# A change to a kernel

A Trainium2 kernel in raw Bass. Each change is traced through the code before it is run; then its result is given, and at the end why.

## The inputs

From the reference program:

~~~python
kernel_name = 'mk_xattn_ffn_d2_seqx_r8_7acc7f'
~~~

The reference program's inputs, by name, type and shape:

~~~text
x: float32 [8, 256, 128]
ctx_1024: float32 [8, 256, 128]
mask_Bx16xS2_ik1: int32 [8, 16, 256]
L0_xattn_Wq: float32 [128, 128]
L0_xattn_bq: float32 [128]
L0_xattn_Wk: float32 [128, 128]
L0_xattn_bk: float32 [128]
L0_xattn_Wv: float32 [128, 128]
L0_xattn_bv: float32 [128]
L0_ffn_W_router: float32 [128, 8]
L0_ffn_b_router: float32 [8]
L0_ffn_W1: float32 [8, 128, 512]
L0_ffn_b1: float32 [8, 512]
L0_ffn_W2: float32 [8, 512, 128]
L0_ffn_b2: float32 [8, 128]
L1_xattn_w_q: float32 [1024, 128]
L1_xattn_w_k: float32 [1024, 128]
L1_xattn_w_v: float32 [1024, 128]
L1_xattn_w_o: float32 [128, 1024]
L1_ffn_W_gate: float32 [128, 8]
L1_ffn_Wg: float32 [8, 128, 352]
L1_ffn_Wu: float32 [8, 128, 352]
L1_ffn_Wd: float32 [8, 352, 128]
~~~

## The kernel

This version passes the check below. Parts that the changes do not touch are left out, as marked.

~~~python
from contextlib import ExitStack
import numpy as np
import concourse.bass as bass
import concourse.mybir as mybir
from concourse.alu_op_type import AluOpType as ALU
F32, F32R, BF16 = mybir.dt.float32, mybir.dt.float32r, mybir.dt.bfloat16
I32, U32 = mybir.dt.int32, mybir.dt.uint32
ACT = mybir.ActivationFunctionType
AX = mybir.AxisListType.X
P = 128
B, S, D, H = 8, 256, 128, 16
QT = S // P
T = B * S
TT = T // P
# ... lines 15 to 17 left out
G = H // HB
M1 = H // 2
E, TOPK = 8, 2
F0, F1 = 512, 352
# ... lines 22 to 28 stand in the diff
NOWHERE = 5000
EPS = 1e-5
MASKED0 = float(2 ** 30)
MASKED1 = 1e30
# ... lines 33 to 37 left out
for _name, _w in (("ident", P), ("cq", 1), ("ck", 1), ("part1", 1), ("part2", 1), ("one8", E),
                  ("choice", E), ("region", E), ("lots", T // P), ("tile", NTILE), ("dest", TT * TOPK)):
# ... lines 40 to 76 left out
def program(nc, a, out):
    xs = [nc.dram_tensor(f"dispatch{n}", (ROWS, PAY), F32, kind="Internal").ap() for n in range(2)]
    yc = [nc.dram_tensor(f"results{n}", (TOPK * T, D), F32, kind="Internal").ap() for n in range(2)]
    with ExitStack() as ctx:
        def sb(name, shape, dt=F32):
            return ctx.enter_context(nc.sbuf_tensor(name, shape, dt))
        ps = ctx.enter_context(nc.psum_tensor("ps", [P, 8, 512], F32))
# ... lines 84 to 90 left out
        b1t = sb("b1t", [P, E, C0])
        stage = sb("stage", [P, 2, 1024])
        w_up = sb("w_up", [P, E * 2 * 2 * F1], F32R)
        w_dn = sb("w_dn", [P, E * C0 * D])
# ... lines 95 to 111 left out
        hot = sb("hot", [P, QT, TOPK, E], BF16)
# ... lines 113 to 116 left out
        dlt = sb("dlt", [P, TT])
        den = sb("den", [P, TT])
        hp = sb("hp", [P, QT, TOPK, E])
        sloti = sb("sloti", [P, 2, QT, TOPK], U32)
# ... lines 121 to 132 stand in the diff
        chib = sb("chib", [P, 2, S], F32R)
        ex = chib[:, :, :].rearrange("p r (l n) -> p r l n", l=2)
        dsti = sb("dsti", [P, 4], U32)
        mx1 = sb("mx1", [P, 2, 2, 3])
# ... lines 137 to 143 left out
        ident = cst("ident")
# ... lines 145 to 152 left out
        b2_bc = work[:, 12288:13312]
# ... lines 154 to 171 left out
        xt = work[:, 0:4 * PAY].rearrange("p (r n) -> p r n", r=4)
        he = work[:, 1024:2048].rearrange("p (r n) -> p r n", r=2)
        ht = work[:, 2048:3072].rearrange("p (r n) -> p r n", r=2)
        hb = work[:, 3072:4096].rearrange("p (r n) -> p r n", r=2)
        ye = work[:, 4096:4096 + 4 * D].rearrange("p (r n) -> p r n", r=4)
        sg = work[:, 5120:5120 + 2 * F1].rearrange("p (r n) -> p r n", r=2)
        yfin = work[:, 8192:12288].rearrange("p (c t d) -> p c t d", c=TOPK, t=TT)
        once = """consts_in bias_in xa_in xb_in wv_in wr_in wo_in b1_in b2_in mask_in
            st_in0 st_in1 wqk_in wqk_hi he_pad wqk_split wup_split st_split w2_in wd_in
            cb_ready mask_clear mask_ones mask_ready v0_clear v0_ready bias_chain bias_ready blank_set blank_ready slots_blank0 slots_blank1
            qk_chi v_evac a_psum a_max mt_psum qm_ready b_psum b_exp ot_psum o_rec o_mul mx_clear seen_set
            s_psum s_max s_nb s_exp s_rec s_norm pt_psum pt_evac v1_evac op_psum wl_hi wl_split up_in0 up_in1 up_hi up_lo fin_in0 fin_in1 fin_in2 fin_in3 fin_one fin_sum out_done
            passed_sp passed_ve passed_po ln0_stats rs0_ready ve_chain ve_root""".split()
        twice = dict(ctx_in0=64, ctx_in1=64, ctx_hi=B, ctx_split=B, ln_stats0=0, ln_stats1=4 * B, rs_chain0=0, rs_chain1=13 * (B - 1), rs_ready0=0, rs_ready1=B - 1, xn_ready=B, xt_psum=B, x_hi=B, x_split=B,
# ... lines 186 to 196 stand in the diff
        block = ctx.enter_context(nc.Block())
        def settle(eng):
            eng.sem_inc(s[{nc.sync: "passed_sp", nc.vector: "passed_ve"}.get(eng, "passed_po")], 1)
        def no(b):
            return 2 * b[0] + b[1]
        def par(b):
            return b[1] % 2
        def half(b):
            return b[0] + b[1] // 2
        def off(b, d):
            return (b[0], b[1] + d)
        def tno(t):
            return 4 * t[0] + t[1]
        def tq(t):
            return t[0] + t[1] // 4
        def pipeline(prologue, body, epilogue):
            prologue()
            for k in range(B):
                body((0, k), k < B - 1, k > 0)
            epilogue((0, B - 1))
        def pieces(b):
            q0 = {0: 0, 5: 4, 6: 8, 7: 12}.get(no(b)) if isinstance(b[0], int) else None
            return [] if q0 is None else list(range(q0, q0 + 4))
        def piece_parts(q):
            return stage[:, q % 2, 0:F1], w_up[:, 2 * q * F1:(2 * q + 1) * F1], w_up[:, (2 * q + 1) * F1:(2 * q + 2) * F1]
# ... lines 222 to 249 stand in the diff
            sp.dma_start(cf[:, :], a["cf"]).then_inc(s["consts_in"], 16)
            sp.dma_start(brow, a["brow"].to_broadcast([3, NB])).then_inc(s["bias_in"], 16)
            sp.dma_start(ct[:, 0, :], a["ctxT"][:, 0:S]).then_inc(s["ctx_in0"], 16)
# ... lines 253 to 255 left out
            sp.dma_start(x_sb[:, 4:TT, :], a["x"][4 * P:T, :].rearrange("(t p) d -> p t d", p=P)).then_inc(s["xb_in"], 16)
            sp.dma_start(wr[:, 0, :], a["wr0"]).then_inc(s["wr_in"], 16)
            sp.dma_start(wr[:, 1, :], a["wr1"]).then_inc(s["wr_in"], 16)
            sp.dma_start(b1t[:, :, :], a["b1t"]).then_inc(s["b1_in"], 16)
            sp.dma_start(b2_bc[:, :], a["b2"].to_broadcast([P, E * D])).then_inc(s["b2_in"], 16)
            sp.dma_start(wo1[:, :, :], a["wo1"]).then_inc(s["wo_in"], 16)
            sp.wait_ge(s["blank_ready"], 1)
            for l in range(2):
                sp.dma_start(xs[l][ROWS - P:ROWS, :], blank[:, :]).then_inc(s[f"slots_blank{l}"], 16)
            sp.dma_start(w_dn[:, :], a["w2"]).then_inc(s["w2_in"], 16)
# ... lines 266 to 269 left out
            for k in range(2, B):
                context(0, (0, k))
            def tiles(l):
                sp.wait_ge(*after(l, "ends_ready", 1))
                for e in range(E):
                    row = sp.value_load(ends_i[0:1, l, e:e + 1], min_val=e * REGION, max_val=e * REGION + T)
                    sp.dma_start(xs[l][bass.ds(row, P), :], blank[:, :]).then_inc(s[f"slots_blank{l}"], 16)
                sp.wait_ge(s[f"slots_blank{l}"], 16 * (1 + E))
# ... lines 278 to 300 stand in the diff
                results(0, (0, k))
                sp.dma_start(ct[:, k, :], a["ctxT"][:, k * S:(k + 1) * S]).then_inc(s[f"ctx_in{k}"], 16)
            sp.dma_start(w_dn[:, 0:E * C1 * D], a["wd"]).then_inc(s["wd_in"], 16)
            for k in range(2, B):
                sp.wait_ge(*after(0, "comb", k - 1))
# ... lines 306 to 309 left out
            for q in range(4):
                for ch in range(TOPK):
# ... lines 312 to 314 left out
        def _(pe):
            m = ps[:, 7, :]
            def transpose_x(l, c, free):
# ... lines 318 to 320 left out
                for t in range(QT):
                    tr = pe.transpose(m[:, t * P:(t + 1) * P], xn[:, par(c), t, :], ident)
                tr.then_inc(s["xt_psum"], 1)
            def project0(c, u):
# ... lines 325 to 336 left out
                for gi in range(2):
# ... lines 338 to 341 left out
                    mm = pe.matmul(o, sel[:, g * P:(g + 1) * P], maskb[:, no(c), :], start=False, stop=True)
                mm.then_inc(s["qk_psum"], 1)
            def values0(c):
                pe.wait_ge(*after(0, "qk_ready", 4 * no(c) + 3))
                for t in range(QT):
                    o = ps[:, 4, t * P:(t + 1) * P]
                    pe.matmul(o, ct[:, par(c), t * P:(t + 1) * P], wv0[:, :], start=True, stop=False)
                    mm = pe.matmul(o, cstb("ones"), cstb("bv"), start=False, stop=True)
                mm.then_inc(s["v_psum"], 1)
# ... lines 351 to 375 left out
            def transpose_max(c, gp):
                pe.wait_ge(s["a_max"], H * no(c) + 8 * gp + 8)
                for t in range(QT):
                    tr = pe.transpose(m[:, t * P:(t + 1) * P], mx0[:, gp, t, :], ident)
                tr.then_inc(s["mt_psum"], 1)
            def mix0(b, g):
# ... lines 382 to 388 left out
                for t in range(QT):
                    for j in range(HB):
                        h = HB * g + j
                        mm = pe.matmul(ps[32 * j:32 * j + 32, 6, (g % 2) * S:(g % 2 + 1) * S], v0[:, par(b), t, h, :],
# ... lines 393 to 395 left out
            def untranspose0(b):
                pe.wait_ge(*after(0, "pv_evac", 2 * no(b) + 2))
                for t in range(QT):
                    for g in range(G):
                        tr = pe.transpose(ps[:, 6 + t, g * P:(g + 1) * P], ot0[:, par(b), g, t * P:(t + 1) * P], ident)
                tr.then_inc(s["ot_psum"], 1)
            def transpose_t2(l, b, free):
# ... lines 403 to 405 left out
                for t in range(QT):
                    tr = pe.transpose(m[:, t * P:(t + 1) * P], pay[:, par(b), t, 0, 0:D], ident)
                tr.then_inc(s["t2_psum"], 1)
            def logits(l, b, free):
# ... lines 410 to 412 left out
                for t in range(QT):
                    o = m[:, t * E:(t + 1) * E]
                    mm = pe.matmul(o, xnt[:, t * P:(t + 1) * P], wr[:, l, :], start=True, stop=bool(l))
                    if l == 0:
                        mm = pe.matmul(o, cstb("ones"), cstb("br"), start=False, stop=True)
                mm.then_inc(s["lg_psum"], 1)
            def prefix(l, b, free):
# ... lines 420 to 430 left out
                mm = pe.matmul(m[:, E:QT * E], ones, hots[:, 0, :], start=False, stop=True, skip_group_check=True)
                if last:
                    o = m[:, QT * E:(QT + 1) * E]
                    pe.matmul(o, ones, seen[:, par(b), :], start=False, stop=False, skip_group_check=True)
                    for t in range(QT):
                        mm = pe.matmul(o, ones, hots[:, t, :], start=False, stop=(t == QT - 1), skip_group_check=True)
                mm.then_inc(s["pfx_psum"], 1)
            pe.wait_ge(s["consts_in"], 16)
            def body0(b):
                c, c2, d = off(b, 1), off(b, 2), off(b, -1)
                for n in range(H):
# ... lines 442 to 449 left out
                    if n == 2 and ahead(b, -1):
                        if ahead(b, 0):
                            pe.wait_ge(s["qm_ready"], 2 * no(b) + 2)
                        else:
                            pe.wait_ge(*after(0, "hp_done", no(d)))
# ... lines 455 to 488 left out
            batches(body0)
            def experts(l):
                pe.wait_ge(*after(l, "table_ready", 1))
# ... lines 492 to 537 stand in the diff
                if u == 0:
                    pe.wait_ge(*after(1, "x_split", no(c) + 1))
                if u == 4:
                    pe.wait_ge(*after(1, "ctx_split", no(c) + 1))
                for k in range(2):
                    for n, (i, j) in enumerate(((0, 0), (1, 0), (0, 1))):
                        mm = pe.matmul(ps[:, bank, k * S:(k + 1) * S], w1p[:, w, i, (mm_ + k) * P:(mm_ + k + 1) * P],
                                       hl[:, par(c), w, j, :], start=(n == 0), stop=(n == 2))
                mm.then_inc(s["qk_psum"], 1)
# ... lines 547 to 550 left out
            def values1(c, n, free, bank=7):
                t, hf = divmod(n, 2)
                pe.wait_ge(*free)
                for k, (i, j) in enumerate(((0, 0), (1, 0), (0, 1))):
                    mm = pe.matmul(ps[:, bank, :], hl[:, par(c), 1, i, t * P:(t + 1) * P], w1p[:, 2, j, hf * 512:(hf + 1) * 512],
                                   start=(k == 0), stop=(k == 2))
                mm.then_inc(s["v_psum"], 1)
# ... lines 558 to 575 left out
            def turn1(b, pp, first):
# ... lines 577 to 580 left out
                for e in range(2):
                    for k in range(3):
                        tr = pe.transpose(ps[:, 4 + e, k * P:(k + 1) * P], p1[:, pp % 2, e, k * P:(k + 1) * P], ident)
                tr.then_inc(s["pt_psum"], 1)
            def mix1(b, pp, first):
# ... lines 586 to 591 left out
                c0 = (pp % 2) * S
# ... lines 593 to 595 left out
                for e in range(2):
                    mm = pe.matmul(ps[64 * e:64 * e + 64, 6, c0 + P:c0 + S],
                                   v1[:, par(b), 1, (2 * pp + e) * DK1:(2 * pp + e + 1) * DK1],
                                   pt1[:, pp % 2, e, S:3 * P], start=False, stop=True, skip_group_check=True)
                mm.then_inc(s["pv_psum"], 1)
            def output1(b, free):
                pe.wait_ge(*free)
                pe.wait_ge(*after(1, "pv_evac", 4 * no(b) + 4))
                for t in range(QT):
                    for k in range(M1):
                        mm = pe.matmul(m[:, t * P:(t + 1) * P], ot1[:, k, t * P:(t + 1) * P], wo1[:, k, :],
# ... lines 607 to 680 left out
        def _(act):
# ... lines 682 to 684 left out
            def x_high(l, c):
                act.wait_ge(*after(l, "xt_psum", no(c) + 1))
                act.activation(hl[:, par(c), 0, 0, :], m[:, 0:S], ACT.Copy).then_inc(s["x_hi"], 1)
# ... lines 688 to 693 left out
            def values_out0(c):
# ... lines 695 to 697 left out
                act.activation(v0[:, par(c), :, :, 0:DK0], ps[:, 4, 0:S].rearrange("p (t h n) -> p t h n", t=QT, h=H),
                               ACT.Copy).then_inc(s["v_evac"], 1)
# ... lines 700 to 704 left out
            def take_out0(b, hf):
                act.wait_ge(*after(0, "pv_psum", 4 * no(b) + 2 * hf + 2))
                act.activation(ot0[:, par(b), 2 * hf:2 * hf + 2, :], ps[:, 6, :].rearrange("p (g n) -> p g n", g=2),
                               ACT.Copy).then_inc(s["pv_evac"], 1)
            def t2_out(l, b):
                act.wait_ge(*after(l, "t2_psum", no(b) + 1))
                act.activation(xnt[:, :], m[:, 0:S], ACT.Copy).then_inc(s["t2_evac"], 1)
# ... lines 712 to 715 left out
            act.activation(wqk[:, :, 0, :], stage[:, 0, :].rearrange("p (w n) -> p w n", w=2), ACT.Copy).then_inc(s["wqk_hi"], 1)
            act.wait_ge(s["mask_in"], 16)
            act.wait_ge(s["mask_clear"], 1)
            act.activation(maskb[0:H, :, :], maskraw, ACT.Copy).then_inc(s["mask_ready"], 1)
# ... lines 720 to 739 left out
            x_high(0, (0, 0))
            low_base((0, 0), 0)
            low_base((0, 0), 1)
# ... lines 743 to 766 stand in the diff
            experts(0)
            def qk_out(c, u, bank=7):
                act.wait_ge(*after(1, "qk_psum", 8 * no(c) + u + 1))
                dst = (kt1 if u // 4 else qt1)[:, par(c), 2 * (u % 4):2 * (u % 4) + 2, :]
                act.activation(dst, ps[:, bank, :].rearrange("p (k n) -> p k n", k=2), ACT.Copy).then_inc(s["qk_ready"], 1)
            def v_out(c, n, bank=7):
                t, hf = divmod(n, 2)
                act.wait_ge(*after(1, "v_psum", 4 * no(c) + n + 1))
                act.activation(v1[:, par(c), t, hf * 512:(hf + 1) * 512], ps[:, bank, :], ACT.Copy).then_inc(s["v1_evac"], 1)
            def load_piece(q):
                if q:
                    act.wait_ge(s["wl_split"] if q == 1 else s["up_lo"], 3 if q == 1 else q - 1)
                act.dma_start(stage[:, q % 2, 0:F1], a["wgu"][:, q * F1:(q + 1) * F1]).then_inc(s[f"up_in{q % 2}"], 16)
            act.wait_ge(s["wl_split"], 3)
            load_piece(0)
            def exps1(b, pp, first):
# ... lines 783 to 787 left out
                for e in range(2):
                    bk = ps[:, 2 * (pp % 2) + e, :]
                    for t, cols in ((0, slice(0, P)), (1, slice(P, 3 * P))):
                        ac = act.activation(p1[:, pp % 2, e, cols], bk[:, cols], ACT.Exp, scale=SC1,
                                            bias=nb1[:, pp % 2, e, t:t + 1], accum_out=rs1[:, pp % 2, e, t:t + 1])
                ac.then_inc(s["s_exp"], 1)
            def take_out1(b, k, first=False):
# ... lines 795 to 797 left out
                act.activation(ot1[:, 2 * k:2 * k + 2, :], ps[:, 6, :].rearrange("p (k n) -> p k n", k=2),
                               ACT.Copy).then_inc(s["pv_evac"], 1)
# ... lines 800 to 849 left out
        def _(ve):
# ... lines 851 to 938 left out
            def choose(l, b, parts=range(4)):
# ... lines 940 to 954 left out
                if 3 in parts:
                    ve.wait_ge(*after(l, "hot_done", n + 1))
                    need(ve, *after(l, "seen_done", 2 * n))
                    ve.tensor_tensor(hots[:, :, :], hot[:, :, 0, :], hot[:, :, 1, :], ALU.add).then_inc(s["hots_done"], 1)
            def weight_gap(l):
                ve.wait_ge(*after(l, "top_done", 2 * B))
                ve.tensor_tensor(dlt[:, :], top[:, :, 1], top[:, :, 0], ALU.subtract).then_inc(s["diff_done"], 1)
            def weigh(l):
                w = wts[:, l, :, :]
                ve.wait_ge(*after(l, "exp_done", 1))
                ve.tensor_scalar(den[:, :], edl[:, :], 1.0, None, ALU.add).then_inc(s["wts_den"], 1)
# ... lines 966 to 968 left out
                ve.tensor_tensor(w[:, :, 1], edl[:, :], w[:, :, 0], ALU.mult).then_inc(s["wts_done"], 1)
                ve.wait_ge(*after(l, "wts_done", 1))
            def place(l, b):
# ... lines 972 to 974 left out
                ve.tensor_tensor(hp[:, :, :, :], hot[:, :, :, :], pos[:, :, None, :].broadcast_to([P, QT, TOPK, E]),
                                 ALU.mult).then_inc(s["hp_done"], 1)
                ve.wait_ge(*after(l, "hp_done", n + 1))
                with nc.allow_low_precision(reason="slots are whole numbers"):
                    ve.tensor_reduce(sloti[:, par(b), :, :], hp[:, :, :, :], AX, ALU.add).then_inc(s["slot_ready"], 1)
            def table(l):
                k = 0
                def link(op):
                    nonlocal k
                    k += 1
                    op.then_inc(s["table"], 1)
                    ve.wait_ge(*after(l, "table", k))
                one = slice(0, 1)
                total = m[one, QT * E:(QT + 1) * E]
                ve.tensor_copy(ends_i[:, l, :], total).then_inc(s["ends_ready"], 1)
                link(ve.tensor_tensor(cnt[:, :], total, cst("region")[one, :], ALU.subtract))
                link(ve.tensor_tensor(lots[:, :, :], cnt[:, :, None].broadcast_to([1, E, T // P]),
                                      cst("lots")[one, None, :].broadcast_to([1, E, T // P]), ALU.is_gt))
                link(ve.tensor_reduce(ntl[:, :], lots[:, :, :], AX, ALU.add))
                link(ve.tensor_tensor_scan(ends[:, :], cst("one8")[one, :], ntl[:, :], 0.0, ALU.mult, ALU.add))
                link(ve.tensor_tensor(past[:, :, :], cst("tile")[one, :, None].broadcast_to([1, NTILE, E]),
                                      ends[:, None, :].broadcast_to([1, NTILE, E]), ALU.is_ge))
                link(ve.tensor_reduce(which[:, :], past[:, :, :], AX, ALU.add))
                link(ve.tensor_tensor(pastn[:, :, :], past[:, :, :], ntl[:, None, :].broadcast_to([1, NTILE, E]), ALU.mult))
                link(ve.tensor_reduce(before[:, :], pastn[:, :, :], AX, ALU.add))
                link(ve.tensor_tensor(before[:, :], cst("tile")[one, :], before[:, :], ALU.subtract))
                link(ve.tensor_scalar(before[:, :], before[:, :], float(P), None, ALU.mult))
                link(ve.scalar_tensor_tensor(out=before[:, :], in0=which[:, :], scalar=float(REGION), in1=before[:, :],
# ... lines 1003 to 1010 stand in the diff
                        link(ve.scalar_tensor_tensor(out=packf[:, :], in0=part, scalar=float(8 ** j), in1=packf[:, :],
                                                     op0=ALU.mult, op1=ALU.add))
                ve.tensor_copy(tile_e[:, l, :], packf[:, :]).then_inc(s["table_ready"], 1)
                ve.wait_ge(*after(l, "table_ready", 1))
            def split_bias(cols):
                x, h, o = brow[:, cols], browh[:, cols], brow_out[:, cols]
                link(ve.tensor_copy(h, x))
                link(ve.scalar_tensor_tensor(out=x, in0=h, scalar=cst("part1")[split3, :], in1=x, op0=ALU.mult, op1=ALU.add))
                link(ve.tensor_copy(h, x))
                ve.scalar_tensor_tensor(out=o, in0=h, scalar=cst("part2")[split3, :], in1=x, op0=ALU.mult,
                                        op1=ALU.add).then_inc(s["bias_ready"], 1)
# ... lines 1022 to 1062 left out
            ve.memset(whichp[:, :], 0.0).then_inc(s["mx_clear"], 1)
# ... lines 1064 to 1067 left out
            for part in range(2):
                for k in range(4):
                    stats0(k, part)
                ve.wait_ge(s["ln0_stats"], 4 * (part + 1))
# ... lines 1072 to 1077 left out
            ve.tensor_tensor(wqk[:, :, 1, :], stage[:, 0, :].rearrange("p (w n) -> p w n", w=2), wqk[:, :, 0, :],
                             ALU.subtract).then_inc(s["wqk_split"], 1)
# ... lines 1080 to 1096 left out
            batches(body0)
            def experts(l):
                if l == 0:
                    ve.wait_ge(s["b1_in"], 16)
# ... lines 1101 to 1141 stand in the diff
            experts(0)
            def combine(l, c):
                ve.wait_ge(*after(l, f"y_in{par(c)}", 32 * (half(c) + 1)))
                for ch in range(TOPK):
                    for t in range(QT):
                        w = wts[:, l, QT * no(c) + t, ch:ch + 1]
                        op = ve.scalar_tensor_tensor(out=tokens(c, t), in0=ybuf[:, par(c), ch, t, :], scalar=w,
                                                     in1=tokens(c, t), op0=ALU.mult, op1=ALU.add)
                    if ch == 0:
                        op.then_inc(s["comb_one"], 1)
                        ve.wait_ge(*after(l, "comb_one", no(c) + 1))
                op.then_inc(s["comb"], 1)
                ve.wait_ge(*after(l, "comb", no(c) + 1))
# ... lines 1155 to 1157 left out
            def row_max1(b, pp, first):
# ... lines 1159 to 1168 left out
                ve.tensor_scalar(nb1[:, r, :, :], mx1[:, r, :, 0:2], -SC1, None, ALU.mult).then_inc(s["s_nb"], 1)
# ... lines 1170 to 1182 left out
            def attend1(b):
                ve.wait_ge(s["op_psum"], no(b) + 1)
                for t in range(QT):
                    ve.tensor_tensor(tokens(b, t), tokens(b, t), m[:, t * P:(t + 1) * P], ALU.add).then_inc(s["x_add"], 1)
# ... lines 1187 to 1255 left out
        def _(po):
# ... lines 1257 to 1320 left out
            po.tensor_scalar(seen[:, 0, :], cst("region"), 1.0 / P, None, ALU.mult).then_inc(s["seen_set"], 1)
            context_split(0, (0, 1))
            norm_in0((0, 1))
            had = [0, 0]
# ... lines 1325 to 1327 left out
            def split_piece(src, n, q, more):
                if more:
                    load(q + 1, src, n)
                po.wait_ge(s[f"st_in{q % 2}"], 16 * had[q % 2])
# ... lines 1332 to 1335 left out
                po.tensor_tensor(lo, st, hi, ALU.subtract).then_inc(s["wup_split"], 1)
# ... lines 1337 to 1345 left out
            def send(l, b):
                po.wait_ge(*after(l, "pay_dest", 2 * no(b) + 2))
                po.wait_ge(*after(l, "pay_copy", no(b) + 1))
                po.wait_ge(*after(l, "slot_ready", no(b) + 1))
                for t in range(QT):
                    for ch in range(TOPK):
                        po.indirect_dma_start(xs[l], bass.IndirectOffsetOnAxis(ap=sloti[:, par(b), t, ch:ch + 1], axis=0),
                                              pay[:, par(b), t, ch, :], None, bounds_check=ROWS - 1,
                                              oob_is_err=False).then_inc(s[f"sent{par(b)}"], 16)
# ... lines 1355 to 1358 left out
            def body0(b):
# ... lines 1360 to 1375 left out
                if ahead(b, -1):
                    count_seen(0, off(b, -1))
                    send(0, off(b, -1))
                if no(b) == B - 1:
                    for w in range(2):
                        po.dma_start(stage[:, w, :], a["w1p"][:, w * 1024:(w + 1) * 1024]).then_inc(s[f"st_in{w}"], 16)
                        had[w] += 1
            po.wait_ge(s["slots_blank0"], 16)
# ... lines 1384 to 1409 stand in the diff
                n = 8 * no(b) + pp
                r = pp % 2
                po.wait_ge(s["s_rec"], n + 1)
                po.tensor_tensor(p1[:, r, :, 0:P], p1[:, r, :, 0:P], rc1[:, r, :, 0:1].broadcast_to([P, 2, P]), ALU.mult)
                po.tensor_tensor(p1[:, r, :, P:3 * P], p1[:, r, :, P:3 * P], rc1[:, r, :, 1:2].broadcast_to([P, 2, 2 * P]),
                                 ALU.mult).then_inc(s["s_norm"], 1)
            def body1(b, more, behind):
                for pp in range(M1):
                    norm1(b, pp)
                    if pp == 2 and more:
                        inverse_root(1, off(b, 2), 0)
# ... lines 1421 to 1434 left out
            po.tensor_scalar(seen[:, 0, :], cst("region"), 1.0 / P, None, ALU.mult).then_inc(s["seen_set"], 1)
# ... lines 1436 to 1490 left out
~~~

## The check

Each version is built for the chip and then run in the instruction-level simulator with its race detector on. The run must end, and the outputs must be finite and agree with the reference within bounds. A version can fail by a data race, a semaphore race, a deadlock, NaN or inf, wrong values, a read of memory that it has not written, or a refusal by the build. The simulator fills memory that was never written with NaN and refuses most reads of bytes that still belong to an earlier tile.

## Change 1, to the kernel above

~~~diff
--- before.py
+++ after.py
@@ -22,7 +22,8 @@
 C0 = F0 // P
 C1 = -(-F1 // P)
 FP1 = C1 * P
-NTILE = 40
+NTILE = 39
+WORDS = -(-NTILE // 4)
 REGION = T + P
 ROWS = E * REGION + P
 PAY = D + 1
@@ -121,12 +122,12 @@
         cnt = sb("cnt", [1, E])
         ntl = sb("ntl", [1, E])
         ends = sb("ends", [1, E])
-        whichp = sb("whichp", [1, NTILE + 8])
-        which = whichp[:, 3:3 + NTILE]
-        packf = sb("packf", [1, NTILE // 4 + 1])
+        whichp = sb("whichp", [1, 4 * WORDS])
+        which = whichp[:, 0:NTILE]
+        packf = sb("packf", [1, WORDS])
         before = sb("before", [1, NTILE])
         ends_i = sb("ends_i", [1, 2, E], I32)
-        tile_e = sb("tile_e", [1, 2, NTILE // 4 + 1], I32)
+        tile_e = sb("tile_e", [1, 2, WORDS], I32)
         tile_row = sb("tile_row", [1, 2, NTILE], I32)
         rec0 = sb("rec0", [P, QT, H])
         att0 = sb("att0", [P, QT, H, DK0])
@@ -186,11 +187,11 @@
                      qk_psum=4 * B, qk_ready=4 * B, v_psum=B, pv_psum=4 * B, pv_evac=2 * B, x_add=B,
                      pay_ready=B, pay_dest=2 * B, pay_copy=B, t2_psum=B, t2_evac=B, lg_psum=B, top_done=2 * B, idx_done=2 * B,
                      hot_done=B, hots_done=B, seen_done=2 * (B - 1), diff_done=1, exp_done=1, wts_den=1, wts_one=1, wts_done=1, pfx_psum=B,
-                     hp_done=B, slot_ready=B, sent0=256, sent1=256, table=19, table_ready=1, ends_ready=1,
+                     hp_done=B, slot_ready=B, sent0=256, sent1=256, table=17, table_ready=1, ends_ready=1,
                      e_x=NTILE, e_xhi=NTILE, e_xlo=NTILE, e_h=NTILE, e_hs=0, e_hcopy=NTILE, e_ht=NTILE,
-                     e_htev=NTILE, e_y=NTILE, e_yev=NTILE, e_dst=NTILE, comb_one=B, comb=B, y_in0=128, y_in1=128)
+                     e_htev=2 * NTILE, e_y=NTILE, e_yev=NTILE, e_dst=NTILE, comb_one=B, comb=B, y_in0=128, y_in1=128)
         for k in range(4):
-            twice.update({f"xe_in{k}": 4 * NTILE, f"es_out{k}": 4 * NTILE})
+            twice.update({f"xe_in{k}": 16 * len(range(k, NTILE, 4)), f"es_out{k}": 16 * len(range(k, NTILE, 4))})
         s = {n: ctx.enter_context(nc.semaphore(n)) for n in [*once, *twice]}
         def after(l, name, count):
             return s[name], count + l * twice[name]
@@ -222,28 +223,15 @@
         def ahead(b, d):
             return not isinstance(b[0], int) or 0 <= no(b) + d < B
         def need(eng, sem, count):
-            if not (isinstance(count, int) and count <= 0):
+            if count > 0:
                 eng.wait_ge(sem, count)
         def batches(body):
             for k in range(-1, B + 1):
                 body((0, k))
-        def steps(eng, step, begin=lambda i: None):
-            table = begin(0)
-            for k in range(4):
-                step((0, k), k, table)
-            with eng.Fori(1, NTILE // 4) as i:
-                table = begin(i)
-                for k in range(4):
-                    step((i, k), 4, table)
-            table = begin(NTILE // 4)
-            for k in range(3):
-                step((0, NTILE + k), NTILE + k, table)
-        def experts_of(eng, l, i):
-            return eng.value_load(tile_e[0:1, l, bass.ds(i, 1)], min_val=0, max_val=8 ** 6 - 1)
-        def expert(table, t, d):
-            return (table >> (3 * (t[1] % 4 - d + 3))) & 7
-        def live(known, d):
-            return known - d >= 0 and (known < NTILE or known - d < NTILE)
+        def word_of(eng, l, t):
+            return eng.value_load(tile_e[0:1, l, t // 4:t // 4 + 1], min_val=0, max_val=8 ** 4 - 1)
+        def expert(word, t):
+            return (word >> (3 * (t % 4))) & 7
         @block.sync
         def _(sp):
             sp.dma_start(x_sb[:, 0:4, :], a["x"][0:4 * P, :].rearrange("(t p) d -> p t d", p=P)).then_inc(s["xa_in"], 16)
@@ -278,23 +266,20 @@
                 sp.wait_ge(*after(l, "table_ready", 1))
                 sp.wait_ge(*after(l, "sent0", 16 * QT * TOPK * B // 2))
                 sp.wait_ge(*after(l, "sent1", 16 * QT * TOPK * B // 2))
-                for k in range(4):
-                    row = sp.value_load(tile_row[0:1, l, k:k + 1], min_val=0, max_val=ROWS - P)
+                for t in range(NTILE):
+                    k = t % 4
+                    if t >= 4:
+                        sp.wait_ge(*after(l, "e_x", t - 3))
+                        sp.wait_ge(*after(l, "e_dst", t - 3))
+                    row = sp.value_load(tile_row[0:1, l, t:t + 1], min_val=0, max_val=ROWS - P)
                     sp.dma_start(xt[:, k, :], xs[l][bass.ds(row, P), :]).then_inc(s[f"xe_in{k}"], 16)
-                with sp.Fori(1, NTILE // 4) as i:
-                    for k in range(4):
-                        sp.wait_ge(*after(l, "e_x", 4 * i + k - 3))
-                        sp.wait_ge(*after(l, "e_dst", 4 * i + k - 3))
-                        settle(sp)
-                        row = sp.value_load(tile_row[0:1, l, bass.ds(4 * i + k, 1)], min_val=0, max_val=ROWS - P)
-                        sp.dma_start(xt[:, k, :], xs[l][bass.ds(row, P), :]).then_inc(s[f"xe_in{k}"], 16)
             def results(l, c):
                 for ch in range(TOPK):
                     src = yc[l][ch * T + no(c) * S:ch * T + (no(c) + 1) * S, :].rearrange("(t p) d -> p t d", p=P)
                     sp.dma_start(ybuf[:, par(c), ch, :, :], src).then_inc(s[f"y_in{par(c)}"], 16)
             def all_out(l):
                 for k in range(4):
-                    sp.wait_ge(*after(l, f"es_out{k}", 16 * (NTILE // 4)))
+                    sp.wait_ge(*after(l, f"es_out{k}", 16 * len(range(k, NTILE, 4))))
             tiles(0)
             all_out(0)
             for k in range(2):
@@ -492,46 +477,47 @@
                 pe.wait_ge(s["up_lo" if l else "wup_split"], 2 * E if l else E)
                 pe.wait_ge(s["wd_in" if l else "w2_in"], 16)
                 pe.wait_ge(*after(l, "hp_done", B))
-                if l == 1:
+                if l:
                     pe.wait_ge(s["he_pad"], 1)
                 cc, ff = (C1, F1) if l else (C0, F0)
-                def step(t, known, table):
-                    e_up = expert(table, t, 1) if live(known, 1) else None
-                    e_dn = expert(table, t, 3) if live(known, 3) else None
-                    if live(known, 0):
-                        pe.wait_ge(*after(l, f"xe_in{t[1] % 4}", 16 * (tq(t) + 1)))
-                        if known:
-                            pe.wait_ge(*after(l, "e_xlo", tno(t)))
-                        pe.transpose(ps[:, 0, 0:P], xt[:, t[1] % 4, 0:D], ident).then_inc(s["e_x"], 1)
-                    if live(known, 1):
-                        u = off(t, -1)
-                        pe.wait_ge(*after(l, "e_xlo", tno(u) + 1))
-                        if known > 2:
-                            pe.wait_ge(*after(l, "e_hcopy", tno(u) - 1))
+                e = []
+                for t in range(NTILE + 3):
+                    if t < NTILE:
+                        if t % 4 == 0:
+                            word = word_of(pe, l, t)
+                        e.append(expert(word, t))
+                        pe.wait_ge(*after(l, f"xe_in{t % 4}", 16 * (t // 4 + 1)))
+                        if t:
+                            pe.wait_ge(*after(l, "e_xlo", t))
+                        pe.transpose(ps[:, 0, 0:P], xt[:, t % 4, 0:D], ident).then_inc(s["e_x"], 1)
+                    u = t - 1
+                    if 0 <= u < NTILE:
+                        pe.wait_ge(*after(l, "e_xlo", u + 1))
+                        if u >= 2:
+                            pe.wait_ge(*after(l, "e_hcopy", u - 1))
                         for half_ in range(2 if l else 1):
-                            bk = 1 + 2 * par(u) + half_ if l else 1 + par(u)
+                            bank = 1 + 2 * (u % 2) + half_ if l else 1 + u % 2
                             for n, (i, j) in enumerate(((0, 0), (1, 0), (0, 1))):
-                                w = w_up[:, bass.ds(e_up * (ff * (4 if l else 2)) + (2 * half_ + j) * ff, ff)]
-                                mm = pe.matmul(ps[:, bk, 0:ff], ex[:, par(u), i, :], w, start=(n == 0), stop=(n == 2))
+                                w = w_up[:, bass.ds(e[u] * (ff * (4 if l else 2)) + (2 * half_ + j) * ff, ff)]
+                                mm = pe.matmul(ps[:, bank, 0:ff], ex[:, u % 2, i, :], w, start=(n == 0), stop=(n == 2))
                         mm.then_inc(s["e_h"], 1)
-                    if live(known, 2):
-                        u = off(t, -2)
-                        pe.wait_ge(*after(l, "e_hcopy", tno(u) + 1))
-                        if known > 3:
-                            pe.wait_ge(*after(l, "e_htev", tno(u) - 1))
+                    u = t - 2
+                    if 0 <= u < NTILE:
+                        pe.wait_ge(*after(l, "e_hcopy", u + 1))
+                        if u >= 2:
+                            pe.wait_ge(*after(l, "e_htev", (u - 1) * (1 if l else 2)))
                         for k in range(cc):
-                            tr = pe.transpose(ps[:, 5 + par(u), k * P:(k + 1) * P], he[:, par(u), k * P:(k + 1) * P], ident)
+                            tr = pe.transpose(ps[:, 5 + u % 2, k * P:(k + 1) * P], he[:, u % 2, k * P:(k + 1) * P], ident)
                         tr.then_inc(s["e_ht"], 1)
-                    if live(known, 3):
-                        u = off(t, -3)
-                        pe.wait_ge(*after(l, "e_htev", tno(u) + 1))
-                        if known > 3:
-                            pe.wait_ge(*after(l, "e_yev", tno(u)))
+                    u = t - 3
+                    if u >= 0:
+                        pe.wait_ge(*after(l, "e_htev", (u + 1) * (1 if l else 2)))
+                        if u:
+                            pe.wait_ge(*after(l, "e_yev", u))
                         for k in range(cc):
-                            mm = pe.matmul(ps[:, 7, 0:D], ht[:, par(u), k * P:(k + 1) * P],
-                                           w_dn[:, bass.ds(e_dn * (cc * D) + k * D, D)], start=(k == 0), stop=(k == cc - 1))
+                            mm = pe.matmul(ps[:, 7, 0:D], ht[:, u % 2, k * P:(k + 1) * P],
+                                           w_dn[:, bass.ds(e[u] * (cc * D) + k * D, D)], start=(k == 0), stop=(k == cc - 1))
                         mm.then_inc(s["e_y"], 1)
-                steps(pe, step, lambda i: experts_of(pe, l, i))
             experts(0)
             def project1(c, u, bank=7):
                 w, mm_ = u // 4, 2 * (u % 4)
@@ -743,24 +729,38 @@
             batches(body0)
             weight_exp(0)
             def experts(l):
-                def step(t, known, table):
-                    if live(known, 0):
-                        act.wait_ge(*after(l, "e_x", tno(t) + 1))
-                        if known > 1:
-                            act.wait_ge(*after(l, "e_h", tno(t) - 1))
-                        act.activation(ex[:, par(t), 0, :], ps[:, 0, 0:P], ACT.Copy).then_inc(s["e_xhi"], 1)
-                    if live(known, 1):
-                        u = off(t, -1)
-                        act.wait_ge(*after(l, "e_h", tno(u) + 1))
+                if l == 0:
+                    act.wait_ge(s["b1_in"], 16)
+                    act.wait_ge(*after(l, "table_ready", 1))
+                e = []
+                for t in range(NTILE + 3):
+                    if t < NTILE:
                         if l == 0:
-                            if known > 2:
-                                act.wait_ge(*after(l, "e_ht", tno(u) - 1))
-                            act.activation(he[:, par(u), :], ps[:, 1 + par(u), :], ACT.Copy).then_inc(s["e_hcopy"], 1)
+                            if t % 4 == 0:
+                                word = word_of(act, l, t)
+                            e.append(expert(word, t))
+                        act.wait_ge(*after(l, "e_x", t + 1))
+                        if t >= 2:
+                            act.wait_ge(*after(l, "e_h", t - 1))
+                        act.activation(ex[:, t % 2, 0, :], ps[:, 0, 0:P], ACT.Copy).then_inc(s["e_xhi"], 1)
+                    u = t - 1
+                    if 0 <= u < NTILE:
+                        act.wait_ge(*after(l, "e_h", u + 1))
+                        if l == 0:
+                            if u >= 2:
+                                act.wait_ge(*after(l, "e_ht", u - 1))
+                            act.activation(he[:, u % 2, :], ps[:, 1 + u % 2, :], ACT.Copy).then_inc(s["e_hcopy"], 1)
                         else:
-                            if known > 2:
-                                act.wait_ge(*after(l, "e_hcopy", tno(u) - 1))
-                            act.activation(sg[:, par(u), :], ps[:, 1 + 2 * par(u), 0:F1], ACT.Silu).then_inc(s["e_hs"], 1)
-                steps(act, step)
+                            if u >= 2:
+                                act.wait_ge(*after(l, "e_hcopy", u - 1))
+                            act.activation(sg[:, u % 2, :], ps[:, 1 + 2 * (u % 2), 0:F1], ACT.Silu).then_inc(s["e_hs"], 1)
+                    u = t - 2
+                    if l == 0 and 0 <= u < NTILE:
+                        act.wait_ge(*after(l, "e_ht", u + 1))
+                        if u >= 2:
+                            act.wait_ge(*after(l, "e_y", u - 1))
+                        act.activation(ht[:, u % 2, 3 * P:4 * P], ps[:, 5 + u % 2, 3 * P:4 * P], ACT.Relu,
+                                       bias=b1t[:, bass.ds(e[u], 1), 3]).then_inc(s["e_htev"], 1)
             for w in range(3):
                 act.wait_ge(s[f"st_in{w % 2}"], 16 * (E // 2 + 1 + w // 2))
                 act.activation(w1p[:, w, 0, :], stage[:, w % 2, :], ACT.Copy).then_inc(s["wl_hi"], 1)
@@ -1003,8 +1003,8 @@
                                              op0=ALU.mult, op1=ALU.add))
                 link(ve.tensor_scalar(tile_row[:, l, :], before[:, :], float(E * REGION), None, ALU.min))
                 link(ve.tensor_scalar(which[:, :], which[:, :], float(E - 1), None, ALU.min))
-                for j in range(6):
-                    part = whichp[:, j:j + 4 * (NTILE // 4) + 1:4]
+                for j in range(4):
+                    part = whichp[:, j:j + 4 * WORDS - 3:4]
                     if j == 0:
                         link(ve.tensor_copy(packf[:, :], part))
                     else:
@@ -1101,41 +1101,45 @@
                     ve.wait_ge(s["b2_in"], 16)
                 else:
                     ve.memset(he[:, :, F1:FP1], 0.0).then_inc(s["he_pad"], 1)
-                def step(t, known, table):
-                    e2 = expert(table, t, 2) if l == 0 and live(known, 2) else None
-                    e3 = expert(table, t, 3) if l == 0 and live(known, 3) else None
-                    if live(known, 0):
-                        ve.wait_ge(*after(l, "e_xhi", tno(t) + 1))
-                        ve.tensor_tensor(ex[:, par(t), 1, :], ps[:, 0, 0:P], ex[:, par(t), 0, :], ALU.subtract).then_inc(s["e_xlo"], 1)
-                    if l == 1 and live(known, 1):
-                        u = off(t, -1)
-                        ve.wait_ge(*after(l, "e_hs", tno(u) + 1))
-                        if known > 2:
-                            ve.wait_ge(*after(l, "e_ht", tno(u) - 1))
-                        ve.tensor_tensor(he[:, par(u), 0:F1], sg[:, par(u), :], ps[:, 2 + 2 * par(u), 0:F1], ALU.mult).then_inc(s["e_hcopy"], 1)
-                    if live(known, 2):
-                        u = off(t, -2)
-                        ve.wait_ge(*after(l, "e_ht", tno(u) + 1))
-                        if known > 3:
-                            ve.wait_ge(*after(l, "e_y", tno(u) - 1))
+                e = []
+                for t in range(NTILE + 3):
+                    if t < NTILE:
                         if l == 0:
-                            for k in range(C0):
-                                b1 = b1t[:, bass.ds(e2, 1), k]
-                                op = ve.tensor_scalar(ht[:, par(u), k * P:(k + 1) * P], ps[:, 5 + par(u), k * P:(k + 1) * P],
-                                                      b1, 0.0, ALU.add, ALU.max)
-                            op.then_inc(s["e_htev"], 1)
+                            if t % 4 == 0:
+                                word = word_of(ve, l, t)
+                            e.append(expert(word, t))
+                        ve.wait_ge(*after(l, "e_xhi", t + 1))
+                        ve.tensor_tensor(ex[:, t % 2, 1, :], ps[:, 0, 0:P], ex[:, t % 2, 0, :],
+                                         ALU.subtract).then_inc(s["e_xlo"], 1)
+                    u = t - 1
+                    if l and 0 <= u < NTILE:
+                        ve.wait_ge(*after(l, "e_hs", u + 1))
+                        if u >= 2:
+                            ve.wait_ge(*after(l, "e_ht", u - 1))
+                        ve.tensor_tensor(he[:, u % 2, 0:F1], sg[:, u % 2, :], ps[:, 2 + 2 * (u % 2), 0:F1],
+                                         ALU.mult).then_inc(s["e_hcopy"], 1)
+                    u = t - 2
+                    if 0 <= u < NTILE:
+                        ve.wait_ge(*after(l, "e_ht", u + 1))
+                        if u >= 2:
+                            ve.wait_ge(*after(l, "e_y", u - 1))
+                        if l == 0:
+                            for k in range(C0 - 1):
+                                op = ve.tensor_scalar(ht[:, u % 2, k * P:(k + 1) * P], ps[:, 5 + u % 2, k * P:(k + 1) * P],
+                                                      b1t[:, bass.ds(e[u], 1), k], 0.0, ALU.add, ALU.max)
                         else:
-                            ve.tensor_copy(ht[:, par(u), 0:FP1], ps[:, 5 + par(u), 0:FP1]).then_inc(s["e_htev"], 1)
-                    if live(known, 3):
-                        u = off(t, -3)
-                        ve.wait_ge(*after(l, "e_y", tno(u) + 1))
-                        if not (known < 4 or (isinstance(u[0], int) and tno(u) < 4)):
-                            ve.wait_ge(*after(l, f"es_out{u[1] % 4}", 16 * tq(u)))
+                            op = ve.tensor_copy(ht[:, u % 2, 0:FP1], ps[:, 5 + u % 2, 0:FP1])
+                        op.then_inc(s["e_htev"], 1)
+                    u = t - 3
+                    if u >= 0:
+                        ve.wait_ge(*after(l, "e_y", u + 1))
+                        if u >= 4:
+                            ve.wait_ge(*after(l, f"es_out{u % 4}", 16 * (u // 4)))
                         if l == 0:
-                            ve.tensor_tensor(ye[:, u[1] % 4, :], ps[:, 7, 0:D], b2_bc[:, bass.ds(e3 * D, D)], ALU.add).then_inc(s["e_yev"], 1)
+                            ve.tensor_tensor(ye[:, u % 4, :], ps[:, 7, 0:D], b2_bc[:, bass.ds(e[u] * D, D)],
+                                             ALU.add).then_inc(s["e_yev"], 1)
                         else:
-                            ve.tensor_copy(ye[:, u[1] % 4, :], ps[:, 7, 0:D]).then_inc(s["e_yev"], 1)
-                steps(ve, step, (lambda i: None) if l else (lambda i: experts_of(ve, l, i)))
+                            ve.tensor_copy(ye[:, u % 4, :], ps[:, 7, 0:D]).then_inc(s["e_yev"], 1)
             for w in range(3):
                 ve.wait_ge(s["wl_hi"], w + 1)
                 ve.tensor_tensor(w1p[:, w, 1, :], stage[:, w % 2, :], w1p[:, w, 0, :], ALU.subtract).then_inc(s["wl_split"], 1)
@@ -1384,26 +1388,21 @@
             batches(body0)
             po.wait_ge(s["wl_split"], 1)
             po.dma_start(stage[:, 0, :], a["w1p"][:, 2048:3072]).then_inc(s["st_in0"], 16)
-            had[0] += 1
             def experts(l):
-                def scatter(u):
-                    po.wait_ge(*after(l, "e_dst", tno(u) + 1))
-                    po.wait_ge(*after(l, "e_yev", tno(u) + 1))
-                    settle(po)
-                    k = u[1] % 4
-                    po.indirect_dma_start(yc[l], bass.IndirectOffsetOnAxis(ap=dsti[:, k:k + 1], axis=0), ye[:, k, :], None,
-                                          bounds_check=TOPK * T - 1, oob_is_err=False).then_inc(s[f"es_out{k}"], 16)
-                def step(t, known, table):
-                    if live(known, 3):
-                        scatter(off(t, -3))
-                    if live(known, 0):
-                        k = t[1] % 4
-                        po.wait_ge(*after(l, f"xe_in{k}", 16 * (tq(t) + 1)))
-                        if not (known < 4):
-                            po.wait_ge(*after(l, f"es_out{k}", 16 * tq(t)))
-                            settle(po)
+                for t in range(NTILE + 3):
+                    u = t - 3
+                    if u >= 0:
+                        k = u % 4
+                        po.wait_ge(*after(l, "e_dst", u + 1))
+                        po.wait_ge(*after(l, "e_yev", u + 1))
+                        po.indirect_dma_start(yc[l], bass.IndirectOffsetOnAxis(ap=dsti[:, k:k + 1], axis=0), ye[:, k, :], None,
+                                              bounds_check=TOPK * T - 1, oob_is_err=False).then_inc(s[f"es_out{k}"], 16)
+                    if t < NTILE:
+                        k = t % 4
+                        po.wait_ge(*after(l, f"xe_in{k}", 16 * (t // 4 + 1)))
+                        if t >= 4:
+                            po.wait_ge(*after(l, f"es_out{k}", 16 * (t // 4)))
                         po.tensor_copy(dsti[:, k:k + 1], xt[:, k, D:PAY].bitcast(U32)).then_inc(s["e_dst"], 1)
-                steps(po, step)
             experts(0)
             context_split(1, (0, 0))
             def norm1(b, pp):
~~~

### Trace

1. Hunks, in order.
- NTILE 40 to 39, WORDS = 10.
- `whichp` becomes 40 wide, `which` is columns 0:39, `packf` and `tile_e` are 10 wide.
- Semaphore totals: `table` 19 to 17, `e_htev` NTILE to 2*NTILE, and per-slot `xe_in`/`es_out` totals.
- `need` becomes `count > 0`. `steps`, `live` and `experts_of` go; `word_of` and a new `expert` come.
- SP: tile loads unrolled, `settle` gone. `all_out` counts per slot.
- PE: expert loop unrolled; `e_htev` waits doubled in layer 0.
- ACT: unrolled; in layer 0 it now writes chunk 3 of `ht` from bank 5 + u%2 and increments `e_htev`.
- VE: packing has 4 digits; unrolled; in layer 0 it writes chunks 0..2 of `ht` and increments `e_htev`.
- Pool: unrolled, `settle` gone, `had[0] += 1` gone.

2. Are 39 tiles enough? There are 2048*2 = 4096 rows, which is 32 full tiles. If all 8 experts have a remainder, the remainders sum to a positive multiple of 128, so the full tiles are at most 31, and 31 + 8 = 39. It covers every routing.

3. Packing. `part = whichp[:, j:j + 4 * WORDS - 3:4]` is j:j+37:4. For j=0 that is columns 0..36, ten elements; for j=3 it is 3..39, ten elements, ending inside 40. Column 39 is not written by `which` but by `ve.memset(whichp[:, :], 0.0)`. A word is at most 8^4-1 = 4095, matching `max_val`, and exact in fp32. Tile t sits in word t//4 at bits 3*(t%4), which is what `expert` extracts.

4. Does `table=17` match? Links: cnt, lots, ntl, scan, past, which, pastn, before reduce, subtract, times P, REGION term, tile_row min, which min make 13; four digits make 17. Agreed.

5. Slot totals. Slots 0..2 have 10 tiles (160), slot 3 has 9 (144). `16 * len(range(k, NTILE, 4))` gives these in both the layer offset and `all_out`. Agreed.

6. SP reuse of `xt`. Tile 4 waits `e_x` >= 1 and `e_dst` >= 1, so tile 0 has been transposed and its index copied. Tile 38 waits for 35, which is tile 34, the same slot 2. Pool's reuse of `dsti` at t=4 waits `es_out0` >= 16, the scatter of tile 0; at t=38, 16*9, the scatter of tile 34. The removed `settle` calls only incremented counters named `passed_*`; the waits beside them remain, with constant counts.

7. Layer offsets of `e_htev`. Layer 0 increments it once on ACT and once on VE per tile, 78 in all; layer 1 only on VE, with `after` adding 78. The totals add up, but the total is not yet the order of the partial counts.

8. Can PE's wait for tile 0 be met by the wrong increments? PE's down product waits `pe.wait_ge(*after(l, "e_htev", (u + 1) * (1 if l else 2)))`, which is 2 for u=0. The intended pair is ACT 0 and VE 0; the other candidate pair is ACT 0 and ACT 1.

9. Run PE by hand at t=3: x transpose of tile 3 (needs `e_xlo` >= 3), up product of tile 2 (`e_hcopy` >= 1), then transposes of tile 1 with `e_hcopy` >= 2. For u=1 there is no `e_htev` wait, because of `if u >= 2`. `e_ht` becomes 2. Only then comes the wait for `e_htev` >= 2.

10. Can ACT reach tile 1's `e_htev` while VE has not finished tile 0? ACT at t=2 does Relu of tile 0 (`e_ht` >= 1). At t=3 it needs `e_x` >= 4, `e_h` >= 2, then `e_h` >= 3 and `e_ht` >= 1 for the copy of tile 2, then `e_ht` >= 2 for Relu of tile 1. There is no `e_y` wait at u=1. PE supplies all of these before its wait. VE only has to have done `e_xlo` 3, issued at VE's t=2 before its three `tensor_scalar` instructions on tile 0's `ht`. So VE may stand just before those writes, with ACT having raised `e_htev` to 2 alone.

11. Middle trip, u=20. PE's transposes of tile 21 wait `e_htev` >= 40, and the down product of 20 waits 42. ACT's Relu of 21 waits `e_ht` >= 22 and `e_y` >= 20, both available before the down product of 20. ACT 20 and ACT 21 again make 42 without VE 20. At u=38 there is no later ACT increment, so 78 needs every increment; earlier waits stay ambiguous. When such a wait passes early, PE reads `ht` chunks 0..2 while VE may be writing them.

12. Would another wait close it? VE's `e_xlo` for tile 3 comes after its `ht` writes of tile 0, and `e_xlo` >= 4 would order them, but PE first asks that at t=4. The line that could close it comes too late.

13. New ACT read. ACT reads `ps[:, 5 + u % 2, 3 * P:4 * P]` while VE reads `ps[:, 5 + u % 2, k * P:(k + 1) * P]`: the same bank and quadrants, both released by the same `e_ht`, nothing between them. The Trainium skill's PSUM page states that ScalarE and VectorE reads on one bank and quadrant collide, disjoint columns included. This is a second fault, a bank conflict, if the check treats two reads as one.

14. The operand forms are ordinary: Relu with a [P,1] bias from `b1t`, PSUM source, SBUF destination. `ht` reuse on both engines waits `e_y` >= u-1, so tile u-2 has been consumed. ACT waits `b1_in` and `table_ready` before `word_of`. No later printed line uses `had`.

15. Weighing. The count on `e_htev` is fed by two unordered engines, and PE's waits at 2, 4, … can be met by different increments; this is a semaphore fault on the program's ordering, at the first tile. The shared bank read of step 13 is its closest rival and arises at the same tile, but it rests on two reads counting as a race in the simulator. The forecast is a semaphore race on `e_htev`, with a data race or bank conflict as the alternative.

Verdict before the run: it fails with a semaphore race (chance of passing: 7 in 100).

### Result

The version failed with a data race.

~~~text
PsumBankConflict: PSUM bank conflict (core 0): DVE READ(ps) and the earlier Activation READ(ps) both use PSUM bank 5, partitions 0-31, and nothing orders them: the earlier instruction is Activation instruction #214 and engine DVE is only synchronized with Activation instructions through #212.
Prior Instruction I-11182 : ACT Activation out=[dt.float32@work_set+2432:[[17408, 128], [1, 128]]] in=[dt.float32@ps_set+2944:[[4096, 128], [1, 128]], dt.float32@b1t_set:R[Activation_tmp_11180][[32, 128], [4, 1]], 1, 0] func=ActivationFunctionType.Relu  update:S[e_htev]++1
Current Instruction I-13879 : DVE TensorScalarPtr out=[dt.float32@work_set+2048:[[17408, 128], [1, 128]]] in=[dt.float32@ps_set+2560:[[4096, 128], [1, 128]], dt.float32@b1t_set:R[DVE_tmp_13886][[32, 128], [4, 1]], 0] op0=AluOpType.add reverse0=False op1=AluOpType.max reverse1=False apply_transpose=False is_tensor_scalar_addr=False is_scalar_tensor_tensor=False is_tensor_tensor_scan=False negate_second_output=False 
~~~

## Trying a fix

Step 13 found this fault: Activation #214, the Relu on chunk 3 of tile 0, and DVE's chunk 0 read share bank 5, with DVE synchronized only through #212. Steps 8 to 11 found the ambiguous `e_htev` count. Both need one alternating order between the two engines.

~~~diff
--- before.py
+++ after.py
@@ -760,4 +760,5 @@
                         if u >= 2:
                             act.wait_ge(*after(l, "e_y", u - 1))
+                        act.wait_ge(*after(l, "e_htev", 2 * u + 1))
                         act.activation(ht[:, u % 2, 3 * P:4 * P], ps[:, 5 + u % 2, 3 * P:4 * P], ACT.Relu,
                                        bias=b1t[:, bass.ds(e[u], 1), 3]).then_inc(s["e_htev"], 1)
@@ -1125,4 +1126,5 @@
                             ve.wait_ge(*after(l, "e_y", u - 1))
                         if l == 0:
+                            need(ve, *after(l, "e_htev", 2 * u))
                             for k in range(C0 - 1):
                                 op = ve.tensor_scalar(ht[:, u % 2, k * P:(k + 1) * P], ps[:, 5 + u % 2, k * P:(k + 1) * P],
~~~

VE raises `e_htev` to 2u+1, ACT to 2u+2, and VE starts tile u+1 only then. The bank reads cannot meet, and PE's even counts have one meaning. The total stays 78. The new waits form no cycle: VE at t needs ACT's Relu from t-1, while ACT at t needs VE's writes at t, which follow ACT's earlier `e_xhi`. A fault hidden behind this one, in layer 1 or around the removed `settle` calls, is the remaining risk. Chance of passing: 80 in 100.

The patched version passed the check.

The run confirms that the build and the check accept the patched version; it was not run on a chip. The two waits cure both the bank conflict and the mixed count: the engines now alternate on `e_htev`. They give up the overlap of the two evacuations of a tile, though ACT still takes chunk 3. The try says that both faults need the alternating order, which is too strong: by the printed lines ACT's wait alone orders the two reads of a tile. VE's wait stands before its `ht` writes of a tile, not before that tile's `e_xlo`, and it adds an order only for tiles 37 and 38: up to t=38 the wait for `e_xhi` >= t+1 already puts those writes after ACT's Relu on the tile before. Neither wait was tested alone.

## Why change 1 failed

Two engines may not read one PSUM bank and quadrant at once, even at disjoint columns. The message reports such a pair, and the Trainium skill's PSUM page, cited in step 13, agrees. Before the change VE alone evacuated these banks in layer 0's expert loop, so the single release by `e_ht` was enough.

The second fault, traced but not shown by a run, has its own rule: where every increment adds 1, as on `e_htev`, an increment that a wait did not count must be ordered after that wait or after the increments it counted. With VE as the one source of `e_htev`, queue order gave that.

On a chip an overlap raises `PSUM_COLLISION` and, by that page, readers mostly get wrong data; the failing code permits the overlap, but whether the two reads meet in time there is not run.

The trace in hindsight. Step 13 found the reported pair and the skill's rule, but left it conditional: "if the check treats two reads as one". Step 15 then ranked it below the mixed `e_htev` count. That ranking was the false step: the PSUM page includes reads against reads on the chip, and the message shows that the check does too. Order of meeting also pointed to it: both reads of tile 0 are released by `e_ht` >= 1, while PE's wait for `e_htev` >= 2 stands a trip later, at t=3, after the transposes of tile 1.

The `e_htev` hazard of steps 8 to 11 holds on the printed lines, though no run shows it alone.

To carry over. When a change gives part of one PSUM bank's evacuation to a second engine, check that the two engines' accesses, reads included, are ordered or lie in different banks or quadrants; disjoint columns do not help. Rank such a pair by when its common release comes, against any later ambiguous wait.
